# A change to a kernel

A Trainium2 kernel in raw Bass. Each change is traced through the code before it is run; then its result is given, and at the end why.

## The inputs

The reference program's inputs, by name, type and shape:

~~~text
L0_attn_a_x: float32 [16, 256, 128]
L0_attn_a_Wq: float32 [128, 128]
L0_attn_a_bq: float32 [128]
L0_attn_a_Wk: float32 [128, 128]
L0_attn_a_bk: float32 [128]
L0_attn_a_Wv: float32 [128, 128]
L0_attn_a_bv: float32 [128]
L0_attn_b_w_tor: float32 [128, 128]
L0_attn_b_b_tor: float32 [128]
L0_attn_b_in_proj_w: float32 [384, 128]
L0_attn_b_in_proj_b: float32 [384]
L0_attn_b_out_w: float32 [128, 128]
L0_attn_b_out_b: float32 [128]
L0_ffn_Wr: float32 [128, 8]
L0_ffn_Wg: float32 [8, 128, 512]
L0_ffn_Wu: float32 [8, 128, 512]
L0_ffn_Wd: float32 [8, 512, 128]
~~~

## The kernel

This version passes the check below. Parts that the changes do not touch are left out, as marked.

~~~python
from contextlib import ExitStack
import numpy as np
import concourse.bass as bass
from concourse import mybir
F32 = mybir.dt.float32
F32R = mybir.dt.float32r
BF16 = mybir.dt.bfloat16
I32 = mybir.dt.int32
U32 = mybir.dt.uint32
ALU = mybir.AluOpType
ACT = mybir.ActivationFunctionType
X = mybir.AxisListType.X
P = 128
ROWS, POSITIONS, D = 16, 256, 128
TOKENS = ROWS * POSITIONS
TILES = TOKENS // P
HEADS, HD = 16, 8
SCALE = 1.0 / float(np.sqrt(np.float32(HD)))
EPS = 1e-5
BATCH = 4
TB = BATCH * P
BATCHES = TILES // BATCH
SLOTS = 6
STACK = SLOTS * HD
EXPERTS, HIDDEN, TOPK = 8, 512, 2
CHUNKS = HIDDEN // P
DEPTH_SCALE = float(1.0 / np.sqrt(12))
REGION = TOKENS + P
STEPS = 72
SPARE = STEPS - TOPK * TOKENS // P
REGION_ROWS = EXPERTS * REGION + SPARE * P
C_IDENT, C_UPPER, C_BIAS, C_MASK_A, C_MASK_B, C_EXPERT, C_BASE, C_STEP, C_ROOT, C_END = (int(x) for x in np.cumsum(
# ... lines 33 to 40 left out
    turn = (key[None, :] % 16 - p[:, None] % 16) % 16
# ... lines 42 to 52 left out
    def __init__(self, sem, per=1):
        self.sem, self.per = sem, per
    def start(self, eng):
        eng.sem_inc(self.sem, 2 * self.per)
    def wait(self, eng, n, part=None):
        eng.wait_ge(self.sem, n * self.per + (2 * self.per + (self.per if part is None else part)))
    def before(self, eng, n, back):
        eng.wait_ge(self.sem, n * self.per + (3 - back) * self.per)
class Chain:
    def __init__(self, sem, eng, per):
        self.sem, self.eng, self.per = sem, eng, per
        self.count = 0
    def item(self, n):
        self.n, self.count = n, 0
    def link(self, ins):
        ins.then_inc(self.sem, 1)
        self.count += 1
        self.eng.wait_ge(self.sem, self.n * self.per + self.count)
    def close(self):
        assert self.count == self.per, (self.count, self.per)
def settle(k, eng):
    eng.sem_inc(k.idle, 1)
def emptied(eng, sem, n, s, per):
    if s >= 2:
        eng.wait_ge(sem, (n - s % 2) * (per // 2))
def loop(eng, step, first, unroll, passes, end):
    for t in range(first):
        step(t, t)
    if passes:
        with eng.Fori(0, passes) as i:
            for v in range(unroll):
                step(i * unroll + (first + v), first + v)
    for t in range(first + unroll * passes, end):
        step(t, t)
class Kernel:
    pass
def allocate(nc, ctx):
    k = Kernel()
    k.nc = nc
    def sb(name, shape, dt=F32):
        return ctx.enter_context(nc.sbuf_tensor(name, shape, dt))
    k.idle = ctx.enter_context(nc.semaphore("idle"))
    k.used = []
    def sem(name):
        k.used.append(nc.alloc_semaphore(name))
        return k.used[-1]
    k.sem = sem
    k.bank = [ctx.enter_context(nc.psum_tensor(f"bank{i}", [P, 512], F32)) for i in range(8)]
    k.stream = sb("stream", [P, TILES, D])
    k.const = sb("const", [P, C_END])
    k.ident = k.const[:, C_IDENT:C_UPPER]
# ... lines 104 to 112 left out
    k.rows = sb("rows", [P, 3, D])
# ... lines 114 to 121 left out
def setup(k, d):
# ... lines 123 to 125 left out
    TORUS, Q, K, V = 2, 3, 4, 5
    with ExitStack() as ctx:
        sb = lambda name, shape: ctx.enter_context(nc.sbuf_tensor(f"setup_{name}", shape, F32))
# ... lines 129 to 139 left out
        def _(sp):
            for r in range(3):
                sp.dma_start(k.rows[:, r, :], d.rows[r:r + 1, :].to_broadcast([P, D])).then_inc(loaded, 16)
            for dst, src in fixed:
                sp.dma_start(dst, src).then_inc(loaded, 16)
            sp.wait_ge(staged, 1)
            for j in range(SPARE):
                sp.dma_start(d.routed[EXPERTS * REGION + j * P:EXPERTS * REGION + (j + 1) * P, :],
                             k.zeros[:, :]).then_inc(cleared, 16)
            sp.wait_ge(loaded, 16 * (len(fixed) + 3))
            sp.wait_ge(cleared, 16 * SPARE)
        @block.tensor
        def _(pe):
            pe.wait_ge(staged, 2)
            nc.tensor.matmul(psF[:, 0:3 * D], raw[:, TORUS, :], raw[:, Q:V + 1, :], start=True, stop=True)
            for j, w in enumerate((Q, K)):
                nc.tensor.matmul(psB[:, j:j + 1], raw[:, w, :], cols[:, TORUS:TORUS + 1], start=True, stop=True)
            nc.tensor.matmul(psB[:, P:2 * P], spread[:, :], raw[:, V, :], start=True, stop=True).then_inc(folded, 1)
        @block.vector
        def _(dve):
            nc.vector.memset(k.ones[:, :], 1.0)
            nc.vector.memset(k.zeros[:, :], 0.0).then_inc(staged, 1)
            dve.wait_ge(loaded, 16 * (len(fixed) + 3))
            nc.vector.tensor_copy(spread[:, :], cols[:, TORUS:TORUS + 1].to_broadcast([P, P])).then_inc(staged, 1)
            nc.vector.tensor_copy(k.upper[:, :], k.const[:, C_UPPER:C_BIAS])
            nc.vector.tensor_scalar(whole[:, 0, :], raw[:, 0, :], SCALE, None, ALU.mult)
            nc.vector.tensor_copy(whole[:, 1, :], raw[:, 1, :])
            nc.vector.tensor_scalar(k.cols[:, 0:1], cols[:, 0:1], SCALE, None, ALU.mult)
            nc.vector.tensor_copy(k.cols[:, 1:2], cols[:, 1:2])
            dve.wait_ge(folded, 1)
            nc.vector.tensor_scalar(whole[:, 2, :], psF[:, 0:D], SCALE, None, ALU.mult)
            nc.vector.tensor_copy(whole[:, 3, :], psF[:, D:2 * D]).then_inc(whole_ready, 1)
            nc.vector.tensor_copy(k.wv[1][:, :], psF[:, 2 * D:3 * D])
            nc.vector.tensor_tensor(k.rows[:, 1, :], k.rows[:, 1, :], psB[:, P:2 * P], ALU.add)
            nc.vector.tensor_scalar(k.cols[:, 2:3], psB[:, 0:1], cols[:, Q:Q + 1], SCALE, ALU.add, ALU.mult)
            nc.vector.tensor_tensor(k.cols[:, 3:4], psB[:, 1:2], cols[:, K:K + 1], ALU.add)
            dve.wait_ge(whole_ready, 1)
            nc.vector.tensor_copy(k.split[:, :, 0, :], whole[:, :, :]).then_inc(whole_ready, 1)
            dve.wait_ge(whole_ready, 2)
            nc.vector.tensor_tensor(k.split[:, :, 1, :], whole[:, :, :], k.split[:, :, 0, :].bitcast(F32), ALU.subtract)
# ... lines 180 to 205 left out
def project(k, d, half):
# ... lines 207 to 209 left out
    sem = lambda name, per=1: Signal(k.sem(f"proj_{tag}_{name}"), per)
    normed, turned, copied, high, low = (sem(x) for x in ("normed", "turned", "copied", "high", "low"))
# ... lines 212 to 221 left out
    FIRST, END = 4, BATCHES + 3
    PASSES = (BATCHES - FIRST) // 2
    assert EXPERTS == BATCHES
    with ExitStack() as ctx:
        sb = lambda name, shape, dt=F32: ctx.enter_context(nc.sbuf_tensor(f"proj_{tag}_{name}", shape, dt))
        hi = [sb(f"hi{u}", [P, TB], F32R) for u in range(2)]
        lo = [sb(f"lo{u}", [P, TB], F32R) for u in range(2)]
# ... lines 229 to 235 left out
        def _(sp):
            def step(n, s):
                if prepare and s < EXPERTS:
                    if s >= 2:
                        weights_low.before(sp, n, 2)
                        settle(k, sp)
                    for j, w in enumerate((d.wg, d.wu)):
                        sp.dma_start(stage[s % 2][:, j, :], w[bass.ds(n, 1), :, :].rearrange("a c h -> (a c) h"))\
                            .then_inc(staged[s % 2], 16)
                if 2 <= s < BATCHES + 2:
                    m, u = n - 2, s % 2
                    v_out.wait(sp, m)
                    sp.dma_start(d.v[bass.ds(m * TB, TB), :].rearrange("(t p) c -> p t c", p=P), v[u][:, :, :]).then_inc(stored[u], 16)
                if s >= 3:
                    m, u = n - 3, (s - 3) % 2
                    part2.wait(sp, m)
                    part1.wait(sp, m)
                    for side in range(2):
                        for a in range(2):
                            sp.dma_start(d.parts[side, bass.ds(m, 1), a].rearrange("m j e h t -> (m e h) j t"),
                                         parts[u][64 * a:64 * (a + 1), :, side, :]).then_inc(stored[u], 16)
            loop(sp, step, FIRST, 2, PASSES, END)
            if prepare:
                sp.dma_start(k.wd[:, :, :, :], d.wd.rearrange("e (j p) c -> p e j c", p=P)).then_inc(wd_loaded, 16)
                sp.wait_ge(wd_loaded, 16)
            for u in range(2):
                sp.wait_ge(stored[u], 16 * stores * BATCHES // 2)
        @block.vector
        def _(dve):
            chain = Chain(chain_sem, dve, 1)
            for x in (moments, normed, high, rest1, weights_low):
                x.start(dve)
            def step(n, s):
                if 1 <= s < BATCHES + 1:
                    normalise(k, dve, n - 1, (s - 1) % 2, k.stream, moments, rooted, normed,
                              lambda: turned.before(dve, n - 1, 2))
                if s < BATCHES:
                    chain.item(n)
                    measure(k, chain, n, s % 2, k.stream, moments)
                    chain.close()
                if 2 <= s < BATCHES + 2:
                    m, u = n - 2, s % 2
                    part2.before(dve, m, 2)
                    part1.before(dve, m, 2)
                    for side, ps in enumerate((psq, psk)):
                        part0.wait(dve, m, side + 1)
                        nc.vector.scalar_tensor_tensor(rest[u][:, side, :], ps[u][:, :], bias(side), parts[u][:, 0, side, :],
                                                       ALU.add, ALU.subtract).then_inc(rest1.sem, 1)
                if 1 <= s < BATCHES + 1:
                    m, u = n - 1, (s - 1) % 2
                    copied.wait(dve, m)
                    q_ready.before(dve, m, 2)
                    k_ready.before(dve, m, 2)
                    nc.vector.tensor_copy(hi[u][:, :], k.xT[u][:, :]).then_inc(high.sem, 1)
                if prepare and s < EXPERTS:
                    weights_high.wait(dve, n)
                    nc.vector.tensor_tensor(k.wgu[:, bass.ds(n, 1), :, 1, :].rearrange("p a j h -> p (a j) h"), stage[s % 2][:, :, :],
                                            k.wgu[:, bass.ds(n, 1), :, 0, :].rearrange("p a j h -> p (a j) h").bitcast(F32),
                                            ALU.subtract).then_inc(weights_low.sem, 1)
            loop(dve, step, FIRST, 2, PASSES, END)
        @block.scalar
        def _(act):
            for x in (copied, part0, v_out, part1, weights_high):
                x.start(act)
            def step(n, s):
                if s >= 3:
                    m, u = n - 3, (s - 3) % 2
                    rest1.wait(act, m)
                    nc.scalar.activation(parts[u][:, 1, :, :], rest[u][:, :, :], ACT.Copy).then_inc(part1.sem, 1)
                project_side = lambda side, ps, ready: (
                    ready.wait(act, n - 2),
                    emptied(act, stored[s % 2], n - 2, s - 2, 16 * stores),
                    nc.scalar.activation(parts[s % 2][:, 0, side, :], ps[s % 2][:, :], ACT.Identity, bias=bias(side))
                    .then_inc(part0.sem, 1))
                if 2 <= s < BATCHES + 2:
                    project_side(0, psq, q_ready)
                if 1 <= s < BATCHES + 1:
                    m, u = n - 1, (s - 1) % 2
                    turned.wait(act, m)
                    low.before(act, m, 2)
                    v_ready.before(act, m, 2)
                    nc.scalar.activation(k.xT[u][:, :], psT[u][:, :], ACT.Copy).then_inc(copied.sem, 1)
                if 2 <= s < BATCHES + 2:
                    project_side(1, psk, k_ready)
                    v_ready.wait(act, n - 2)
                    nc.scalar.activation(v[s % 2][:, :, :].rearrange("p t c -> p (t c)"), psv[s % 2][:, :], ACT.Copy).then_inc(v_out.sem, 1)
                if prepare and s < EXPERTS:
                    act.wait_ge(staged[s % 2], (n - s % 2) * 16 + 32)
                    nc.scalar.activation(k.wgu[:, bass.ds(n, 1), :, 0, :].rearrange("p a j h -> p (a j) h"), stage[s % 2][:, :, :],
                                         ACT.Copy).then_inc(weights_high.sem, 1)
            loop(act, step, FIRST, 2, PASSES, END)
        @block.gpsimd
        def _(pool):
            for x in (rooted, low, part2):
                x.start(pool)
            def step(n, s):
                if s < BATCHES:
                    root_of_variance(k, pool, n, s % 2, moments, rooted)
                if s >= 3:
                    m, u = n - 3, (s - 3) % 2
                    part1.wait(pool, m)
                    nc.gpsimd.tensor_tensor(parts[u][:, 2, :, :], rest[u][:, :, :], parts[u][:, 1, :, :], ALU.subtract).then_inc(part2.sem, 1)
                if 1 <= s < BATCHES + 1:
                    m, u = n - 1, (s - 1) % 2
                    high.wait(pool, m)
                    q_ready.before(pool, m, 2)
                    k_ready.before(pool, m, 2)
                    nc.gpsimd.tensor_tensor(lo[u][:, :], k.xT[u][:, :], hi[u][:, :].bitcast(F32), ALU.subtract).then_inc(low.sem, 1)
            loop(pool, step, FIRST, 2, PASSES, END)
        @block.tensor
        def _(pe):
            for x in (turned, q_ready, k_ready, v_ready):
                x.start(pe)
            def step(n, s):
                if 2 <= s < BATCHES + 2:
                    m, u = n - 2, s % 2
                    high.wait(pe, m)
                    low.wait(pe, m)
                    part0.before(pe, m, 2)
                    rest1.before(pe, m, 2)
                    for w, (ps, ready) in enumerate(((psq, q_ready), (psk, k_ready))):
                        for j, (a, b) in enumerate(((0, hi), (1, hi), (0, lo))):
                            last = nc.tensor.matmul(ps[u][:, :], k.split[:, 2 * half + w, a, :], b[u][:, :], start=j == 0, stop=j == 2)
                        last.then_inc(ready.sem, 1)
                if 1 <= s < BATCHES + 1:
                    m, u = n - 1, (s - 1) % 2
                    normed.wait(pe, m)
                    copied.before(pe, m, 2)
                    for t in range(BATCH):
                        last = nc.tensor.transpose(psT[u][:, t * P:(t + 1) * P], k.norm_x[u][:, t, :], k.ident)
                    last.then_inc(turned.sem, 1)
                if 2 <= s < BATCHES + 2:
                    m, u = n - 2, s % 2
                    copied.wait(pe, m)
                    v_out.before(pe, m, 2)
                    for t in range(BATCH):
                        last = nc.tensor.matmul(psv[u][:, t * D:(t + 1) * D], k.xT[u][:, t * P:(t + 1) * P],
                                                k.wv[half][:, :], start=True, stop=True)
                    last.then_inc(v_ready.sem, 1)
            loop(pe, step, FIRST, 2, PASSES, END)
def attend(k, d, half):
# ... lines 377 to 385 left out
    sem = lambda name, per=1: Signal(k.sem(f"att_{tag}_{name}"), per)
    scored, shifted, risen = sem("scored"), sem("shifted"), sem("risen")
    turned, turned_copied = sem("turned"), sem("turned_copied", 2)
# ... lines 389 to 398 left out
    with ExitStack() as ctx:
        sb = lambda name, shape, dt=F32: ctx.enter_context(nc.sbuf_tensor(f"att_{tag}_{name}", shape, dt))
# ... lines 401 to 412 left out
        def scores(u, a):
            return psS[u][a][:, 0:rounds * blk].rearrange("p (h c) -> p h c", c=blk)
        @block.sync
        def _(sp):
            def step(m, s):
                v = s % 2
                if s >= 2:
                    sp.wait_ge(scored.sem, m * BATCH + (2 - BATCH))
                    sp.wait_ge(values.sem, m * BATCH + (2 - BATCH))
                at = bass.ds(m * TB, TB)
                for a in range(2):
                    q_part, k_part = (d.parts[side, bass.ds(m, 1), a].rearrange("m j e h t -> (m j) e (h t)") for side in range(2))
                    for j, (slot, many) in enumerate(((0, 3), (3, 2), (5, 1))):
                        to = slice(64 * a + slot * HD, 64 * a + (slot + many) * HD)
                        sp.dma_start(qs[v][to, :, :], q_part[j:j + 1].to_broadcast([many, HD, rounds * TB])).then_inc(loaded[v], 16)
                        sp.dma_start(ks[v][to, :, :], k_part[0:many]).then_inc(loaded[v], 16)
                for g in range(group):
                    src = d.v[at, :].rearrange("(b q) c -> q b c", q=blk)
                    sp.dma_start(vd[v][blk * g:blk * (g + 1), :, :], src).then_inc(loaded[v], 16)
            loop(sp, step, 2, 2, BATCHES // 2 - 1, BATCHES)
        def batch_loaded(eng, n, s):
            eng.wait_ge(loaded[s // BATCH % 2], (n - s % 8) * (2 * loads) + 16 * loads)
        @block.gpsimd
        def _(pool):
            for x in (values, summed, based):
                x.start(pool)
            for u in range(2):
                for a in range(2):
                    for b in range(nb):
                        nc.gpsimd.tensor_copy(vx[u][:, b, a, :, HD],
                                              mask.rearrange("p (h e) -> p h e", e=HD)[:, :, 0])
            chain = Chain(pool_sem, pool, 1)
            def step(n, s):
                if s < TILES:
                    batch_loaded(pool, n, s)
                    mixed.before(pool, n, 2)
                    for a in range(2):
                        for b in range(nb):
                            vb = vd[s // BATCH % 2][:, (s % BATCH) * nb + b, :].rearrange("p (h a e) -> p a h e", a=2, e=HD)
                            last = nc.gpsimd.tensor_tensor(vx[s % 2][:, b, a, :, 0:HD], vb[:, a],
                                                           mask.rearrange("p (h e) -> p h e", e=HD), ALU.mult)
                    last.then_inc(values.sem, 1)
                if s >= 2 and s - 2 < TILES:
                    m, u = n - 2, s % 2
                    tile = k.stream[:, bass.ds(m, 1), :].rearrange("p a c -> p (a c)")
                    even.wait(pool, m)
                    if second:
                        back.before(pool, m, 2)
                        nc.gpsimd.tensor_tensor(mix[u][:, :], mix[u][:, :], k.rows[:, 1, :], ALU.add).then_inc(summed.sem, 1)
                        mapped_added.before(pool, m, 2)
                        settle(k, pool)
                        nc.gpsimd.tensor_tensor(base[u][:, :], tile, k.rows[:, 2, :], ALU.add).then_inc(based.sem, 1)
                    else:
                        chain.item(m)
                        settle(k, pool)
                        chain.link(nc.gpsimd.tensor_tensor(base[u][:, :], tile, k.rows[:, 0, :], ALU.add))
                        settle(k, pool)
                        nc.gpsimd.tensor_tensor(tile, mix[u][:, :], base[u][:, :], ALU.add).then_inc(summed.sem, 1)
            loop(pool, step, 8, 8, TILES // 8 - 1, TILES + 2)
        @block.tensor
        def _(pe):
            for x in (scored, turned, mixed, back, mapped):
                x.start(pe)
            def score(n, s):
                batch_loaded(pe, n, s)
                shifted.before(pe, n, 2)
                settle(k, pe)
                u, v = s % 2, s // BATCH % 2
                for h in range(rounds):
                    for a in range(2):
                        for b in range(nb):
                            at = slice((s % BATCH) * P + b * blk, (s % BATCH) * P + (b + 1) * blk)
                            rows = slice(64 * a, 64 * a + STACK)
                            last = nc.tensor.matmul(psS[u][a][b * blk:(b + 1) * blk, h * blk:(h + 1) * blk],
                                                    qs[v][rows, h, at], ks[v][rows, h, at], start=True, stop=True,
                                                    tile_position=(64 * a, b * blk))
                last.then_inc(scored.sem, 1)
            def mixing(n, s):
                u = s % 2
                turned_copied.wait(pe, n)
                values.wait(pe, n)
                even.before(pe, n, 1)
                flat = lambda b, i: vx[u][:, b, :, :, :].rearrange("p a h e -> p (a h e)")[
                    :, i * group * (HD + 1):(i + 1) * group * (HD + 1)]
                for b in range(nb):
                    for i in range(turns):
                        last = nc.tensor.matmul(psO[b * blk:(b + 1) * blk, i * group * (HD + 1):(i + 1) * group * (HD + 1)],
                                                probT[u][:, i, b * blk:(b + 1) * blk], flat(b, i), start=True, stop=True,
                                                tile_position=(0, b * blk))
                last.then_inc(mixed.sem, 1)
            def turn(n, s):
                u = s % 2
                risen.wait(pe, n)
                turned_copied.before(pe, n, 1)
                for i in range(turns):
                    last = nc.tensor.transpose(psP[i // 4][:, (i % 4) * P:(i % 4 + 1) * P],
                                               prob[u][:, i * group:(i + 1) * group, :].rearrange("p h c -> p (h c)"), k.ident)
                last.then_inc(turned.sem, 1)
            def turn_back(n, s):
                summed.wait(pe, n)
                back_copied.before(pe, n, 1)
                mapped_added.before(pe, n, 1)
                nc.tensor.transpose(psE[:, 0:P], mix[s % 2][:, :], k.ident).then_inc(back.sem, 1)
            def map_out(n, s):
                back_copied.wait(pe, n)
                nc.tensor.matmul(psE[:, P:2 * P], mixT[s % 2][:, :], k.wout[:, :], start=True, stop=True).then_inc(mapped.sem, 1)
            def step(n, s):
                if s < TILES:
                    score(n, s)
                if second and 3 <= s < TILES + 3:
                    turn_back(n - 3, s - 3)
                if 2 <= s < TILES + 2:
                    mixing(n - 2, s - 2)
                if 1 <= s < TILES + 1:
                    turn(n - 1, s - 1)
                if second and 3 <= s < TILES + 3:
                    map_out(n - 3, s - 3)
            loop(pe, step, 8, 8, TILES // 8 - 1, TILES + 3)
# ... lines 531 to 578 left out
            def step(n, s):
                if s < TILES:
                    soften(n, s)
                if s >= TILES:
                    chain.item(n)
                if 2 <= s < TILES + 2:
                    divide(n - 2, s - 2)
                for _ in range(chain.per - chain.count):
                    dve.sem_inc(chain_sem, 1)
                if second and 3 <= s < TILES + 3:
                    add_map(n - 3, s - 3)
            loop(dve, step, 8, 8, TILES // 8 - 1, TILES + 3)
        @block.scalar
        def _(act):
            for x in (risen, turned_copied, back_copied):
                x.start(act)
            def step(n, s):
                if s < TILES:
                    shifted.wait(act, n)
                    nc.scalar.activation(prob[s % 2][:, :, :], prob[s % 2][:, :, :], ACT.Exp).then_inc(risen.sem, 1)
                if second and 3 <= s < TILES + 3:
                    m, u = n - 3, (s - 3) % 2
                    back.wait(act, m)
                    nc.scalar.activation(mixT[u][:, :], psE[:, 0:P], ACT.Copy).then_inc(back_copied.sem, 1)
                if 1 <= s < TILES + 1:
                    m, u = n - 1, (s - 1) % 2
                    turned.wait(act, m)
                    mixed.before(act, m, 2)
                    half_turns = turns // 2
                    for j in range(2):
                        b, c = (j, 0) if turns == 8 else (0, j * half_turns * P)
                        nc.scalar.activation(probT[u][:, j * half_turns:(j + 1) * half_turns, :].rearrange("p i t -> p (i t)"),
                                             psP[b][:, c:c + half_turns * P], ACT.Copy).then_inc(turned_copied.sem, 1)
            loop(act, step, 8, 8, TILES // 8 - 1, TILES + 3)
def route(k, d, layer):
    nc = k.nc
    tag = "ab"[layer]
    sem = lambda name, per=1: Signal(k.sem(f"route_{tag}_{name}"), per)
    normed, turned, copied, moments, rooted = sem("normed"), sem("turned"), sem("copied"), sem("moments"), sem("rooted", 2)
# ... lines 618 to 622 left out
    per_batch = TOPK * BATCH
    psT = [k.bank[0], k.bank[1]]
    psL, psR, psC = k.bank[2], k.bank[3], k.bank[4]
    with ExitStack() as ctx:
        sb = lambda name, shape, dt=F32: ctx.enter_context(nc.sbuf_tensor(f"route_{tag}_{name}", shape, dt))
# ... lines 628 to 634 left out
        both = [sb(f"both{u}", [P, BATCH, EXPERTS], BF16) for u in range(2)]
# ... lines 636 to 648 left out
        shift = sb("shift", [P, EXPERTS])
        past = sb("past", [1, STEPS, EXPERTS])
        jump = sb("jump", [P, EXPERTS])
        far = sb("far", [1, STEPS, EXPERTS])
        row_f = sb("row_f", [1, STEPS])
        expert_f = sb("expert_f", [1, STEPS])
        block = ctx.enter_context(nc.Block())
        @block.sync
        def _(sp):
            def step(n, s):
                u = s % 2
                at = bass.ds(n * TB, TB)
                sp.dma_start(d.kept[at, :].rearrange("(t p) c -> p t c", p=P),
                             k.stream[:, bass.ds(n * BATCH, BATCH), :]).then_inc(kept[u], 16)
            loop(sp, step, 0, 2, BATCHES // 2, BATCHES)
            sp.wait_ge(table_sem, 1)
            for e in range(EXPERTS):
                end = sp.value_load(count_i[0:1, e:e + 1], min_val=0, max_val=TOKENS)
                sp.dma_start(d.routed[bass.ds(end + e * REGION, P), :], k.zeros[:, :]).then_inc(tails, 16)
            sp.wait_ge(settled, 1)
            sp.dma_start(d.route.rearrange("(t p) c -> p t c", p=P), records[:, :, 0:4]).then_inc(tails, 16)
            sp.wait_ge(tails, 16 * (EXPERTS + 1))
            for u in range(2):
                sp.wait_ge(kept[u], 16 * BATCHES // 2)
        @block.gpsimd
        def _(pool):
            rooted.start(pool)
            def step(n, s):
                u = s % 2
                root_of_variance(k, pool, n, u, moments, rooted)
                if isinstance(n, int) and n == 0:
                    return
                send(n - 1, s - 1)
            def send(n, s):
                u = s % 2
                placed.wait(pool, n)
                settle(k, pool)
                for t in range(BATCH):
                    for j in range(TOPK):
                        pool.indirect_dma_start(
                            d.routed[:, :], bass.IndirectOffsetOnAxis(ap=place[u][:, t, j:j + 1], axis=0),
                            k.norm_x[u][:, t, :], None).then_inc(sent[u], 16)
            loop(pool, step, 2, 2, (BATCHES - 2) // 2, BATCHES)
            send(BATCHES - 1, BATCHES - 1)
            for u in range(2):
                pool.wait_ge(sent[u], 16 * per_batch * BATCHES // 2)
        @block.tensor
        def _(pe):
            for x in (turned, logits, ranked):
                x.start(pe)
            def step(n, s):
                u = s % 2
                normed.wait(pe, n)
                copied.before(pe, n, 2)
                for t in range(BATCH):
                    last = nc.tensor.transpose(psT[u][:, t * P:(t + 1) * P], k.norm_x[u][:, t, :], k.ident)
                last.then_inc(turned.sem, 1)
                copied.wait(pe, n)
                read.before(pe, n, 1)
                for t in range(BATCH):
                    last = nc.tensor.matmul(psL[:, t * EXPERTS:(t + 1) * EXPERTS], k.xT[u][:, t * P:(t + 1) * P],
                                            k.wr[:, :], start=True, stop=True)
                last.then_inc(logits.sem, 1)
                picked.wait(pe, n)
                placed.before(pe, n, 1)
                for t in range(BATCH):
                    out = psR[:, t * EXPERTS:(t + 1) * EXPERTS]
                    nc.tensor.matmul(out, k.upper[:, :], both[u][:, t, :], start=True, stop=False)
                    for e in range(t):
                        nc.tensor.matmul(out, k.ones[:, :], both[u][:, e, :], start=False, stop=False)
                    last = nc.tensor.matmul(out, k.ones[:, :], seen[u][:, :], start=False, stop=True)
                last.then_inc(ranked.sem, 1)
            loop(pe, step, 0, 2, BATCHES // 2, BATCHES)
            placed.wait(pe, BATCHES - 1)
            nc.tensor.matmul(psC[:, 0:EXPERTS], k.ones[:, :], seen[BATCHES % 2][:, :], start=True, stop=True).then_inc(totals, 1)
        @block.scalar
        def _(act):
            for x in (copied, risen):
                x.start(act)
            def step(n, s):
                u = s % 2
                turned.wait(act, n)
                logits.before(act, n, 2)
                nc.scalar.activation(k.xT[u][:, :], psT[u][:, :], ACT.Copy).then_inc(copied.sem, 1)
                gap.wait(act, n)
                placed.before(act, n, 2)
                nc.scalar.activation(rise[u][:, :], less[u][:, :], ACT.Exp).then_inc(risen.sem, 1)
            loop(act, step, 0, 2, BATCHES // 2, BATCHES)
        @block.vector
        def _(dve):
# ... lines 739 to 744 left out
            def step(n, s):
                u = s % 2
                chain.item(n)
                measure(k, chain, n, u, k.stream, moments)
                normalise(k, dve, n, u, k.stream, moments, rooted, normed,
                          lambda: emptied(dve, sent[u], n, s, 16 * per_batch))
                logits.wait(dve, n)
                ins = nc.vector.tensor_copy(logit[u][:, :, :], psL[:, 0:BATCH * EXPERTS].rearrange("p (t e) -> p t e", e=EXPERTS))
                ins.then_inc(read.sem, 1)
                read.wait(dve, n)
                settle(k, dve)
                for t in range(BATCH):
                    last = nc.vector.max(top[u][:, t, :], logit[u][:, t, :])
                chain.link(last)
                settle(k, dve)
                for t in range(BATCH):
                    last = nc.vector.max_index(index[u][:, t, :], top[u][:, t, :], logit[u][:, t, :])
                chain.link(last)
                risen.before(dve, n, 2)
                nc.vector.tensor_tensor(less[u][:, :], top[u][:, :, 1], top[u][:, :, 0], ALU.subtract).then_inc(gap.sem, 1)
                chain.link(nc.vector.tensor_copy(record[u][:, :, 4:6], index[u][:, :, 0:TOPK]))
                chain.link(nc.vector.tensor_tensor(
                    hot[u][:, :, :, :], record[u][:, :, 4:6].unsqueeze(3).to_broadcast([P, BATCH, TOPK, EXPERTS]),
                    number.unsqueeze(1).unsqueeze(1).to_broadcast([P, BATCH, TOPK, EXPERTS]), ALU.is_equal))
                ranked.before(dve, n, 2)
                chain.link(nc.vector.tensor_tensor(both[u][:, :, :], hot[u][:, :, 0, :], hot[u][:, :, 1, :], ALU.add))
                nc.vector.tensor_reduce(four[u][:, :], both[u][:, :, :].rearrange("p t e -> p e t"), X, ALU.add).then_inc(picked.sem, 1)
                risen.wait(dve, n)
                chain.link(nc.vector.tensor_scalar(total[u][:, :], rise[u][:, :], 1.0, None, ALU.add))
                ranked.before(dve, n, 1)
                picked.wait(dve, n)
                nc.vector.tensor_tensor(seen[1 - u][:, :], seen[u][:, :], four[u][:, :], ALU.add)
                chain.link(nc.vector.reciprocal(total[u][:, :], total[u][:, :]))
                chain.link(nc.vector.tensor_scalar(record[u][:, :, 2], total[u][:, :], DEPTH_SCALE, None, ALU.mult))
                nc.vector.tensor_tensor(record[u][:, :, 3], record[u][:, :, 2], rise[u][:, :], ALU.mult)
                ranked.wait(dve, n)
                chain.link(nc.vector.tensor_tensor(
                    rank[u][:, :, :], psR[:, 0:BATCH * EXPERTS].rearrange("p (t e) -> p t e", e=EXPERTS),
                    base.unsqueeze(1).to_broadcast([P, BATCH, EXPERTS]), ALU.add))
                chain.link(nc.vector.tensor_tensor(
                    spot[u][:, :, :, :], hot[u][:, :, :, :],
                    rank[u][:, :, :].unsqueeze(2).to_broadcast([P, BATCH, TOPK, EXPERTS]), ALU.mult))
                chain.link(nc.vector.tensor_reduce(record[u][:, :, 0:TOPK], spot[u][:, :, :, :], X, ALU.add))
                nc.vector.tensor_copy(records[:, bass.ds(n * BATCH, BATCH), :], record[u][:, :, :])
                last = nc.vector.tensor_copy(place[u][:, :, :], record[u][:, :, 0:TOPK])
                last.then_inc(placed.sem, 1)
                chain.close()
            loop(dve, step, 2, 2, BATCHES // 2 - 1, BATCHES)
            links = [0]
            def then(ins):
                ins.then_inc(table_sem, 1)
                links[0] += 1
                dve.wait_ge(table_sem, links[0])
            dve.wait_ge(totals, 1)
            then(nc.vector.tensor_copy(count_i[:, :], psC[:, 0:EXPERTS]))
            then(nc.vector.tensor_scalar(tiles_i[:, :], count_i[:, :], P - 1, None, ALU.add))
            then(nc.vector.tensor_scalar(tiles_i[:, :], tiles_i[:, :], 7, None, ALU.arith_shift_right))
            then(nc.vector.tensor_copy(tiles_f[:, :], tiles_i[:, :]))
            nc.vector.tensor_scalar(jump[:, :], tiles_f[:, :], -float(P), float(REGION), ALU.mult, ALU.add)
            then(nc.vector.tensor_tensor_scan(upto[:, :], tiles_f[:, :], k.zeros[:, 0:EXPERTS], 0.0, ALU.add, ALU.add))
            steps = k.const[0:1, C_STEP:C_ROOT]
            wide = [1, STEPS, EXPERTS]
            then(nc.vector.tensor_tensor(past[:, :, :], steps.unsqueeze(2).to_broadcast(wide),
                                         upto[0:1, :].unsqueeze(1).to_broadcast(wide), ALU.is_ge))
            then(nc.vector.tensor_tensor(far[:, :, :], past[:, :, :], jump[0:1, :].unsqueeze(1).to_broadcast(wide), ALU.mult))
            nc.vector.tensor_reduce(row_f[:, :], far[:, :, :], X, ALU.add)
            then(nc.vector.tensor_reduce(expert_f[:, :], past[:, :, :], X, ALU.add))
            then(nc.vector.scalar_tensor_tensor(row_f[:, :], steps, float(P), row_f[:, :], ALU.mult, ALU.add))
            nc.vector.tensor_copy(k.table[:, :, 0], row_f[:, :])
            nc.vector.tensor_scalar(k.table[:, :, 1], expert_f[:, :], float(EXPERTS - 1), None, ALU.min)
            then(nc.vector.tensor_tensor(shift[:, :], upto[:, :], tiles_f[:, :], ALU.subtract))
            then(nc.vector.scalar_tensor_tensor(shift[:, :], shift[:, :], float(P), base, ALU.mult, ALU.subtract))
            whole = [P, TILES * TOPK, EXPERTS]
            for j in range(TOPK):
                last = nc.vector.tensor_tensor(
                    hots[:, j * TILES:(j + 1) * TILES, :], records[:, :, 4 + j].unsqueeze(2).to_broadcast([P, TILES, EXPERTS]),
                    number.unsqueeze(1).to_broadcast([P, TILES, EXPERTS]), ALU.is_equal)
            then(last)
            then(nc.vector.tensor_tensor(hots[:, :, :], hots[:, :, :], shift[:, :].unsqueeze(1).to_broadcast(whole), ALU.mult))
            then(nc.vector.tensor_reduce(moves[:, :], hots[:, :, :], X, ALU.add))
            for j in range(TOPK):
                last = nc.vector.tensor_tensor(records[:, :, j], records[:, :, j], moves[:, j * TILES:(j + 1) * TILES], ALU.add)
            last.then_inc(settled, 1)
def experts(k, d, layer):
    nc = k.nc
    tag = "ab"[layer]
    sem = lambda name, per=1: Signal(k.sem(f"moe_{tag}_{name}"), per)
    turned, high, low, gated, upped, glowing, hidden = (sem(x) for x in ("turned", "high", "low", "gated", "upped", "glowing", "hidden"))
    crossed, crossed_copied, downed, out_ready = sem("crossed"), sem("crossed_copied"), sem("downed"), sem("out_ready")
    loaded = [k.sem(f"moe_{tag}_loaded{u}") for u in range(2)]
    stored = [k.sem(f"moe_{tag}_stored{u}") for u in range(2)]
    psG, psU = k.bank[0:2], k.bank[2:4]
    psH, psX, psY = k.bank[4], k.bank[5], k.bank[6]
    FIRST, PASSES = 3, (STEPS - 4) // 2
    with ExitStack() as ctx:
        sb = lambda name, shape, dt=F32: ctx.enter_context(nc.sbuf_tensor(f"moe_{tag}_{name}", shape, dt))
        rows = [sb(f"rows{u}", [P, D]) for u in range(2)]
        hi = [sb(f"hi{u}", [P, P], F32R) for u in range(2)]
        lo = [sb(f"lo{u}", [P, P], F32R) for u in range(2)]
        glow = [sb(f"glow{u}", [P, HIDDEN]) for u in range(2)]
        hid = [sb(f"hid{u}", [P, HIDDEN]) for u in range(2)]
        hidT = [sb(f"hidT{u}", [P, HIDDEN]) for u in range(2)]
        out = [sb(f"out{u}", [P, D]) for u in range(2)]
        block = ctx.enter_context(nc.Block())
        @block.sync
        def _(sp):
            def step(n, s):
                u = s % 2
                row = sp.value_load(k.table[0:1, bass.ds(n, 1), 0:1].rearrange("p a c -> p (a c)"), min_val=0, max_val=REGION_ROWS - P)
                if s >= 2:
                    turned.before(sp, n, 2)
                sp.dma_start(rows[u][:, :], d.routed[bass.ds(row, P), :]).then_inc(loaded[u], 16)
            loop(sp, step, FIRST, 2, PASSES, STEPS)
        @block.gpsimd
        def _(pool):
            def step(n, s):
                u = s % 2
                out_ready.wait(pool, n)
                settle(k, pool)
                pool.dma_start(d.expert[bass.ds(n * P, P), :], out[u][:, :]).then_inc(stored[u], 16)
            loop(pool, step, FIRST, 2, PASSES, STEPS)
            for u in range(2):
                pool.wait_ge(stored[u], 16 * STEPS // 2)
        @block.tensor
        def _(pe):
            for x in (turned, gated, upped, crossed, downed):
                x.start(pe)
            def turn(n, s):
                u = s % 2
                pe.wait_ge(loaded[u], (n - s % 2) * 8 + 16)
                low.before(pe, n, 1)
                nc.tensor.transpose(psX[:, 0:P], rows[u][:, :], k.ident).then_inc(turned.sem, 1)
            def up(n, s):
                u = s % 2
                e = pe.value_load(k.table[0:1, bass.ds(n, 1), 1:2].rearrange("p a c -> p (a c)"), min_val=0, max_val=EXPERTS - 1)
                w = lambda j, part: k.wgu[:, bass.ds(e, 1), j, part, :].rearrange("p a c -> p (a c)")
                high.wait(pe, n)
                low.wait(pe, n)
                for j, (ps, free, done) in enumerate(((psG, glowing, gated), (psU, hidden, upped))):
                    free.before(pe, n, 2)
                    for i, (x, part) in enumerate(((hi, 0), (hi, 1), (lo, 0))):
                        last = nc.tensor.matmul(ps[u][:, :], x[u][:, :], w(j, part), start=i == 0, stop=i == 2)
                    last.then_inc(done.sem, 1)
            def cross(n, s):
                u = s % 2
                hidden.wait(pe, n)
                crossed_copied.before(pe, n, 1)
                for c in range(CHUNKS):
                    last = nc.tensor.transpose(psH[:, c * P:(c + 1) * P], hid[u][:, c * P:(c + 1) * P], k.ident)
                last.then_inc(crossed.sem, 1)
            def down(n, s):
                u = s % 2
                e = pe.value_load(k.table[0:1, bass.ds(n, 1), 1:2].rearrange("p a c -> p (a c)"), min_val=0, max_val=EXPERTS - 1)
                crossed_copied.wait(pe, n)
                out_ready.before(pe, n, 1)
                for c in range(CHUNKS):
                    last = nc.tensor.matmul(psY[:, 0:D], hidT[u][:, c * P:(c + 1) * P],
                                            k.wd[:, bass.ds(e, 1), c, :].rearrange("p a c -> p (a c)"),
                                            start=c == 0, stop=c == CHUNKS - 1)
                last.then_inc(downed.sem, 1)
            turn(0, 0)
            def step(n, s):
                if s < STEPS:
                    up(n, s)
                if s >= 1:
                    down(n - 1, s - 1)
                if s + 1 < STEPS:
                    turn(n + 1, s + 1)
                if s < STEPS:
                    cross(n, s)
            loop(pe, step, FIRST, 2, PASSES, STEPS + 1)
        @block.scalar
        def _(act):
            for x in (high, glowing, crossed_copied):
                x.start(act)
            def halve(n, s):
                u = s % 2
                turned.wait(act, n)
                upped.before(act, n, 2)
                nc.scalar.activation(hi[u][:, :], psX[:, 0:P], ACT.Copy).then_inc(high.sem, 1)
            halve(0, 0)
            def step(n, s):
                u = s % 2
                gated.wait(act, n)
                hidden.before(act, n, 2)
                nc.scalar.activation(glow[u][:, :], psG[u][:, :], ACT.Silu).then_inc(glowing.sem, 1)
                if s + 1 < STEPS:
                    halve(n + 1, s + 1)
                crossed.wait(act, n)
                downed.before(act, n, 2)
                nc.scalar.activation(hidT[u][:, :], psH[:, :], ACT.Copy).then_inc(crossed_copied.sem, 1)
            loop(act, step, FIRST, 2, PASSES, STEPS)
        @block.vector
        def _(dve):
            for x in (low, hidden, out_ready):
                x.start(dve)
            def halve(n, s):
                u = s % 2
                high.wait(dve, n)
                upped.before(dve, n, 2)
                nc.vector.tensor_tensor(lo[u][:, :], psX[:, 0:P], hi[u][:, :].bitcast(F32), ALU.subtract).then_inc(low.sem, 1)
            def give(n, s):
                u = s % 2
                downed.wait(dve, n)
                emptied(dve, stored[u], n, s, 16)
                nc.vector.tensor_copy(out[u][:, :], psY[:, 0:D]).then_inc(out_ready.sem, 1)
            halve(0, 0)
            def step(n, s):
                u = s % 2
                if s < STEPS:
                    upped.wait(dve, n)
                    glowing.wait(dve, n)
                    crossed.before(dve, n, 2)
                    nc.vector.tensor_tensor(hid[u][:, :], psU[u][:, :], glow[u][:, :], ALU.mult).then_inc(hidden.sem, 1)
                if s + 1 < STEPS:
                    halve(n + 1, s + 1)
                if s >= 1:
                    give(n - 1, s - 1)
            loop(dve, step, FIRST, 2, PASSES, STEPS + 1)
def combine(k, d, layer):
    nc = k.nc
    tag = "ab"[layer]
    last_layer = layer == 1
    sem = lambda name, per=1: Signal(k.sem(f"join_{tag}_{name}"), per)
    placed, first, joined = sem("placed"), sem("first"), sem("joined")
    loaded = [k.sem(f"join_{tag}_loaded{u}") for u in range(4)]
    fetched = [k.sem(f"join_{tag}_fetched{u}") for u in range(4)]
    stored = [k.sem(f"join_{tag}_stored{u}") for u in range(4)]
    by_position = lambda ap, n: ap.rearrange("(s b) c -> b s c", s=ROWS)[bass.ds(n * (P // ROWS), P // ROWS), :, :]
    with ExitStack() as ctx:
        sb = lambda name, shape, dt=F32: ctx.enter_context(nc.sbuf_tensor(f"join_{tag}_{name}", shape, dt))
        kept = [sb(f"kept{u}", [P, D]) for u in range(4)]
        record = [sb(f"record{u}", [P, 4]) for u in range(4)]
        place = [sb(f"place{u}", [P, TOPK], U32) for u in range(4)]
        got = [sb(f"got{u}", [P, TOPK, D]) for u in range(4)]
        block = ctx.enter_context(nc.Block())
        @block.sync
        def _(sp):
            def step(n, s):
                u = s % 4
                if last_layer:
                    at = bass.ds(n * P, P)
                    src = [(kept[u], d.kept[at, :]), (record[u], d.route[at, :])]
                else:
                    src = [(kept[u], by_position(d.kept, n)), (record[u], by_position(d.route, n))]
                if s >= 4:
                    sp.wait_ge(joined.sem, n - 1)
                if last_layer and s >= 4:
                    sp.wait_ge(stored[u], (n - s % 4) * 4)
                for dst, ap in src:
                    sp.dma_start(dst[:, :], ap).then_inc(loaded[u], 16)
            loop(sp, step, 4, 4, (TILES - 4) // 4, TILES)
        if last_layer:
            @block.scalar
            def _(act):
                def step(n, s):
                    u = s % 4
                    joined.wait(act, n)
                    act.dma_start(by_position(d.out, n), kept[u][:, :]).then_inc(stored[u], 16)
                loop(act, step, 0, 4, TILES // 4, TILES)
                for u in range(4):
                    act.wait_ge(stored[u], 16 * TILES // 4)
        @block.gpsimd
        def _(pool):
            def step(n, s):
                u = s % 4
                placed.wait(pool, n)
                if s >= 4:
                    pool.wait_ge(joined.sem, n - 1)
                settle(k, pool)
                for j in range(TOPK):
                    pool.indirect_dma_start(got[u][:, j, :], None, d.expert[:, :],
                                            bass.IndirectOffsetOnAxis(ap=place[u][:, j:j + 1], axis=0)).then_inc(fetched[u], 16)
            loop(pool, step, 4, 4, (TILES - 4) // 4, TILES)
        @block.vector
        def _(dve):
            for x in (placed, first, joined):
                x.start(dve)
            def ready(n, s):
                u = s % 4
                dve.wait_ge(loaded[u], (n - s % 4) * 8 + 32)
                nc.vector.tensor_copy(place[u][:, :], record[u][:, 0:TOPK]).then_inc(placed.sem, 1)
            def join(n, s):
                u = s % 4
                dve.wait_ge(fetched[u], (n - s % 4) * 8 + 32)
                nc.vector.scalar_tensor_tensor(kept[u][:, :], got[u][:, 0, :], record[u][:, 2:3], kept[u][:, :],
                                               ALU.mult, ALU.add).then_inc(first.sem, 1)
                first.wait(dve, n)
                to = kept[u][:, :] if last_layer else k.stream[:, bass.ds(n, 1), :].rearrange("p a c -> p (a c)")
                nc.vector.scalar_tensor_tensor(to, got[u][:, 1, :], record[u][:, 3:4], kept[u][:, :],
                                               ALU.mult, ALU.add).then_inc(joined.sem, 1)
            def step(n, s):
                if s < TILES:
                    ready(n, s)
                if s >= 2:
                    join(n - 2, s - 2)
            loop(dve, step, 4, 4, (TILES - 4) // 4, TILES + 2)
def finish(k):
    k.nc.clear_and_free_semaphores(k.used)
    k.used = []
    k.nc.all_engine_barrier()
# ... lines 1046 to 1055 left out
_P = "L0_attn_a_", "L0_attn_b_", "L0_ffn_"
def kernel(**inputs):
# ... lines 1058 to 1062 left out
    E_ = D
# ... lines 1064 to 1066 left out
    given = {
# ... lines 1068 to 1070 left out
        "cols": _np.stack([order(a["bq"]), order(a["bk"]), b["b_tor"], order(bq), order(bk)], axis=1),
        "rows": _np.stack([a["bv"], bv, b["out_b"]]),
        "wg": f["Wg"], "wu": f["Wu"], "wd": f["Wd"],
        "const": constants(),
# ... lines 1075 to 1078 left out
    for name, v in given.items():
        v = _np.ascontiguousarray(v)
        arrays[f"in_{name}"] = v
        ap[name] = nc.dram_tensor(f"in_{name}", v.shape, _mybir.dt.from_np(v.dtype), kind="ExternalInput").ap()
    d.x, d.w_split, d.wout, d.wr, d.cols, d.rows = (ap[n] for n in ("x", "w_split", "wout", "wr", "cols", "rows"))
    d.wv, d.wg, d.wu, d.wd, d.const = ap["wv"], ap["wg"], ap["wu"], ap["wd"], ap["const"]
    scratch = lambda name, shape, dt: nc.dram_tensor(name, shape, dt).ap()
    d.parts = scratch("parts", (2, BATCHES, 2, 3, HD, HEADS // 2, TB), BF16)
    d.v = scratch("v_rows", (TOKENS, D), F32)
    d.routed = scratch("routed", (REGION_ROWS, D), F32)
    d.expert = scratch("expert_out", (STEPS * P, D), F32)
    d.kept = scratch("kept", (TOKENS, D), F32)
    d.route = scratch("route", (TOKENS, 4), F32)
    d.out = nc.dram_tensor("out", (TOKENS, D), _mybir.dt.float32, kind="ExternalOutput").ap()
# ... lines 1093 to 1096 left out
~~~

## The check

Each version is built for the chip and then run in the instruction-level simulator with its race detector on. The run must end, and the outputs must be finite and agree with the reference within bounds. A version can fail by a data race, a semaphore race, a deadlock, NaN or inf, wrong values, a read of memory that it has not written, or a refusal by the build. The simulator fills memory that was never written with NaN and refuses most reads of bytes that still belong to an earlier tile.

## Change 1, to the kernel above

~~~diff
--- before.py
+++ after.py
@@ -834,8 +834,8 @@
     loaded = [k.sem(f"moe_{tag}_loaded{u}") for u in range(2)]
     stored = [k.sem(f"moe_{tag}_stored{u}") for u in range(2)]
     psG, psU = k.bank[0:2], k.bank[2:4]
-    psH, psX, psY = k.bank[4], k.bank[5], k.bank[6]
-    FIRST, PASSES = 3, (STEPS - 4) // 2
+    psH, psX, psY = k.bank[4], k.bank[5:7], k.bank[7]
+    FIRST, PASSES = 4, (STEPS - 6) // 2
     with ExitStack() as ctx:
         sb = lambda name, shape, dt=F32: ctx.enter_context(nc.sbuf_tensor(f"moe_{tag}_{name}", shape, dt))
         rows = [sb(f"rows{u}", [P, D]) for u in range(2)]
@@ -872,8 +872,8 @@
             def turn(n, s):
                 u = s % 2
                 pe.wait_ge(loaded[u], (n - s % 2) * 8 + 16)
-                low.before(pe, n, 1)
-                nc.tensor.transpose(psX[:, 0:P], rows[u][:, :], k.ident).then_inc(turned.sem, 1)
+                low.before(pe, n, 2)
+                nc.tensor.transpose(psX[u][:, 0:P], rows[u][:, :], k.ident).then_inc(turned.sem, 1)
             def up(n, s):
                 u = s % 2
                 e = pe.value_load(k.table[0:1, bass.ds(n, 1), 1:2].rearrange("p a c -> p (a c)"), min_val=0, max_val=EXPERTS - 1)
@@ -903,16 +903,17 @@
                                             start=c == 0, stop=c == CHUNKS - 1)
                 last.then_inc(downed.sem, 1)
             turn(0, 0)
+            turn(1, 1)
             def step(n, s):
                 if s < STEPS:
                     up(n, s)
-                if s >= 1:
-                    down(n - 1, s - 1)
-                if s + 1 < STEPS:
-                    turn(n + 1, s + 1)
-                if s < STEPS:
-                    cross(n, s)
-            loop(pe, step, FIRST, 2, PASSES, STEPS + 1)
+                if 1 <= s < STEPS + 1:
+                    cross(n - 1, s - 1)
+                if s + 2 < STEPS:
+                    turn(n + 2, s)
+                if s >= 2:
+                    down(n - 2, s)
+            loop(pe, step, FIRST, 2, PASSES, STEPS + 2)
         @block.scalar
         def _(act):
             for x in (high, glowing, crossed_copied):
@@ -921,19 +922,22 @@
                 u = s % 2
                 turned.wait(act, n)
                 upped.before(act, n, 2)
-                nc.scalar.activation(hi[u][:, :], psX[:, 0:P], ACT.Copy).then_inc(high.sem, 1)
+                nc.scalar.activation(hi[u][:, :], psX[u][:, 0:P], ACT.Copy).then_inc(high.sem, 1)
             halve(0, 0)
-            def step(n, s):
-                u = s % 2
-                gated.wait(act, n)
-                hidden.before(act, n, 2)
-                nc.scalar.activation(glow[u][:, :], psG[u][:, :], ACT.Silu).then_inc(glowing.sem, 1)
-                if s + 1 < STEPS:
-                    halve(n + 1, s + 1)
-                crossed.wait(act, n)
-                downed.before(act, n, 2)
-                nc.scalar.activation(hidT[u][:, :], psH[:, :], ACT.Copy).then_inc(crossed_copied.sem, 1)
-            loop(act, step, FIRST, 2, PASSES, STEPS)
+            halve(1, 1)
+            def step(n, s):
+                if s < STEPS:
+                    gated.wait(act, n)
+                    hidden.before(act, n, 2)
+                    nc.scalar.activation(glow[s % 2][:, :], psG[s % 2][:, :], ACT.Silu).then_inc(glowing.sem, 1)
+                if s >= 1:
+                    m, u = n - 1, (s - 1) % 2
+                    crossed.wait(act, m)
+                    downed.before(act, m, 2)
+                    nc.scalar.activation(hidT[u][:, :], psH[:, :], ACT.Copy).then_inc(crossed_copied.sem, 1)
+                if s + 2 < STEPS:
+                    halve(n + 2, s)
+            loop(act, step, FIRST, 2, PASSES, STEPS + 1)
         @block.vector
         def _(dve):
             for x in (low, hidden, out_ready):
@@ -942,7 +946,7 @@
                 u = s % 2
                 high.wait(dve, n)
                 upped.before(dve, n, 2)
-                nc.vector.tensor_tensor(lo[u][:, :], psX[:, 0:P], hi[u][:, :].bitcast(F32), ALU.subtract).then_inc(low.sem, 1)
+                nc.vector.tensor_tensor(lo[u][:, :], psX[u][:, 0:P], hi[u][:, :].bitcast(F32), ALU.subtract).then_inc(low.sem, 1)
             def give(n, s):
                 u = s % 2
                 downed.wait(dve, n)
@@ -951,16 +955,16 @@
             halve(0, 0)
             def step(n, s):
                 u = s % 2
+                if s + 1 < STEPS:
+                    halve(n + 1, s + 1)
                 if s < STEPS:
                     upped.wait(dve, n)
                     glowing.wait(dve, n)
                     crossed.before(dve, n, 2)
                     nc.vector.tensor_tensor(hid[u][:, :], psU[u][:, :], glow[u][:, :], ALU.mult).then_inc(hidden.sem, 1)
-                if s + 1 < STEPS:
-                    halve(n + 1, s + 1)
-                if s >= 1:
-                    give(n - 1, s - 1)
-            loop(dve, step, FIRST, 2, PASSES, STEPS + 1)
+                if s >= 2:
+                    give(n - 2, s - 2)
+            loop(dve, step, FIRST, 2, PASSES, STEPS + 2)
 def combine(k, d, layer):
     nc = k.nc
     tag = "ab"[layer]
~~~

### Trace

1. The diff, hunk by hunk.
 - Banks: `psX` becomes `k.bank[5:7]` and `psY` becomes `k.bank[7]`. `FIRST` becomes 4 and `PASSES` (72-6)//2 = 33.
 - `turn`: waits `low.before(pe, n, 2)` and writes `psX[u]`.
 - PE: `turn(1, 1)` is added to the prologue. Step is `up(n)`, `cross(n-1)`, `turn(n+2, s)`, `down(n-2, s)`, ending at 74.
 - ACT: `halve(1, 1)` is added. Step is glow n, hidT n-1, `halve(n+2)`, ending at 73.
 - DVE: low reads `psX[u]`. Step is `halve(n+1)`, hid n, `give(n-2)`, ending at 74.

2. Trip counts. `loop` runs 0..3, then n = 4+2i+v for 33 passes (4..69), then 70 up to the end. SP and Pool end at 71, PE and DVE at 73, ACT at 72. In the loop s is 4 or 5, so s%2 matches n%2. The in-loop `s + 2 < STEPS` is always true. The largest n is 69, giving `turn(71)` and `halve(71)`, the last legal item. At s=70 the guard is 72 < 72, false. DVE `halve(n+1)` runs statically at s=70 for item 71 and stops at 71. `cross` covers 0..71 (s = 1..72), `down` covers 0..71 (s = 2..73), hidT 0..71, and `give` 0..71. Every item is produced exactly once.

3. Does `give(n - 2, s - 2)` keep its `emptied` wait inside the loop? `emptied` acts only for s >= 2. In-loop s-2 is 2 or 3, so it acts. For item 2 the wait is (2-0)*8 = 16, meaning store 0 landed. For item 71 it is 70*8 = 560 = 35*16, and the odd items 1..69 number 35. FIRST = 4 is what makes this hold; items 0 and 1 need no wait.

4. `turn(n + 2, s)` passes s, not s+2. Only parity is used. Item 6 (n=4, s=4) waits loaded[0] >= 6*8+16 = 64, and items 0, 2, 4, 6 give 4*16 = 64. Item 71 waits 70*8+16 = 576 = 36*16, and there are 36 odd loads. SP reloads `rows[u]` only after `turned.before(sp, n, 2)`, and that turn had waited for its load, so two loads on one semaphore are never in flight together. The Trainium skill's page on DMA warns of exactly that sharing; this chain avoids it.

5. `psX`, now two banks. PE `turn(n+2)` overwrites the bank of item n. The readers of item n are ACT's `hi` copy and DVE's `lo` subtract. The wait `low.before(pe, n+2, 2)` is low >= n+3, which is low of item n complete. DVE issued that low after `high.wait(dve, n)`, and PE also waited high n in `up(n)`. Both reads are over. ACT may read item n+2's bank while DVE reads item n+1's: these are banks 5 and 6, different. Within one item DVE waits for high before reading, so ACT and DVE do not meet on a bank either. The Trainium skill's page on PSUM names read against read in one bank and quadrant as a collision; this wait closes it.

6. Is `hi[u]` overwritten too early, now that ACT runs two ahead? `halve(n+2)` waits `upped.before(act, n+2, 2)`, upped item n. PE's matmuls complete in program order, so `up(n)`'s reads of `hi` for both psG and psU are done. DVE also reads `hi[u]` for low n: PE waited low n before `up(n)`, so upped n implies low n. `lo[u]` in DVE's `halve(n+1)` waits upped n-1, whose matmuls were its last readers. Closed.

7. The other buffers.
 - `hidT[u]`, item n-1: `downed.before(act, m, 2)` is down of n-3, the last reader of that slot.
 - psH, bank 4: `cross(n-1)` waits crossed_copied of n-2.
 - psY, bank 7: `down(n-2)` waits out_ready of n-3. No other printed access in this block touches bank 7, and its first matmul has `start=c == 0`, so old bits do not matter.
 - `hid[u]`: DVE waits crossed n-2.
 - psG and psU: `free.before(pe, n, 2)` gives glowing and hidden n-2.
 - `glow[u]`: ACT waits hidden n-2.
 - Reads of fresh data wait their own item: `crossed.wait(act, m)` with m = n-1, `crossed_copied.wait(pe, n)` inside `down`, `downed.wait(dve, n)` inside `give`.

8. Deadlock at the start. PE turns 0 and 1: low.before values are 1 and 2, met by DVE's start of 2; loads 0 and 1 are issued without a wait. ACT halves 0 and 1: upped.before is 1 and 2, met by PE's start. DVE does low 0 then low 1. PE step 0: `up(0)`, then `turn(2)` needs low 0 and load 2, which needs turned 0. ACT step 0: glow 0, then halve 2 needs turned 2 and upped 0. DVE step 0: hid 0. PE step 1: `up(1)` needs low 1, `cross(0)` needs hidden 0. ACT step 1: hidT 0 needs crossed 0. PE step 2: `cross(1)` needs crossed_copied 0, and `down(0)` needs the same. No cycle.

9. Middle trip n. PE step n needs high n (ACT step n-2), low n, hidden n-1 and out_ready n-3 (DVE step n-1), and crossed_copied n-2 (ACT step n-1). ACT step n needs PE's gated n, crossed n-1 and turned n+2, all in PE step n, plus downed n-3 from PE step n-1. DVE step n needs high n+1 (ACT step n-1), upped n, glowing n and downed n-2. ACT step n-1 never needs PE step n: its latest need is turned n+1, in PE step n-1. DVE step n-1 needs glowing n-1, which precedes ACT's later waits. Every edge goes backward or to an earlier place in the same step.

10. Last trips. PE step 72: `cross(71)` needs hidden 71 (DVE step 71) and crossed_copied 70 (ACT step 71); `down(70)`. ACT step 72: hidT 71. PE step 73: `down(71)` needs crossed_copied 71 and out_ready 70 (DVE step 72). DVE step 73 gives 71. Pool's final waits of 16*36 per semaphore are met by 36 stores each.

11. Same-engine neighbours and legality. DVE's low, hid and out write different tensors and none reads another's output, so no back-to-back hazard appears. On ACT, `glow`, `hidT` and `hi` are likewise independent. Each DVE instruction has at most one PSUM input. `value_load` in `down` uses n-2, in range 0..71. All eight banks already exist, and no SBUF is added. Each semaphore is still incremented by one producer, in order.

12. Weighing. No fault was found in values, order or counts. The riskiest new access is ACT's `halve(n+2)` overwriting `hi[u]` while DVE's low n might read it; `upped.before(act, n, 2)`, through `low.wait(pe, n)`, closes it. Residual risk is in builder behaviour with the changed dynamic indices and in hidden lines (build, allocate). The forecast is a pass.

Verdict before the run: it passes the check (chance of passing: 91 in 100).

### Result

The version passed the check.

## Why change 1 passed

A near version failed with a data race:

~~~text
PsumBankConflict: PSUM bank conflict (core 0): PE WRITE(bank5) and the earlier Activation READ(bank5) both use PSUM bank 5, partitions 0-31, and nothing orders them: the earlier instruction is Activation instruction #161 and engine PE is only synchronized with Activation instructions through #160.
Prior Instruction I-5012 : ACT Activation wait:S[moe_a_upped]>=1 out=[dt.float32r@moe_a_hi0_set:[[128, 128], [1, 128]]] in=[dt.float32@bank5_set:[[512, 128], [1, 128]], 0, 1, 0] func=ActivationFunctionType.Copy  update:S[moe_a_high]++1
[cut]
~~~

From that version to this one:

~~~diff
--- before.py
+++ after.py
@@ -835,5 +835,5 @@
     stored = [k.sem(f"moe_{tag}_stored{u}") for u in range(2)]
     psG, psU = k.bank[0:2], k.bank[2:4]
-    psH, psX, psY = k.bank[4], k.bank[5], k.bank[6]
+    psH, psX, psY = k.bank[4], k.bank[5:7], k.bank[7]
     FIRST, PASSES = 4, (STEPS - 6) // 2
     with ExitStack() as ctx:
@@ -874,5 +874,5 @@
                 pe.wait_ge(loaded[u], (n - s % 2) * 8 + 16)
                 low.before(pe, n, 2)
-                nc.tensor.transpose(psX[:, u * P:(u + 1) * P], rows[u][:, :], k.ident).then_inc(turned.sem, 1)
+                nc.tensor.transpose(psX[u][:, 0:P], rows[u][:, :], k.ident).then_inc(turned.sem, 1)
             def up(n, s):
                 u = s % 2
@@ -923,5 +923,5 @@
                 turned.wait(act, n)
                 upped.before(act, n, 2)
-                nc.scalar.activation(hi[u][:, :], psX[:, u * P:(u + 1) * P], ACT.Copy).then_inc(high.sem, 1)
+                nc.scalar.activation(hi[u][:, :], psX[u][:, 0:P], ACT.Copy).then_inc(high.sem, 1)
             halve(0, 0)
             halve(1, 1)
@@ -947,5 +947,5 @@
                 high.wait(dve, n)
                 upped.before(dve, n, 2)
-                nc.vector.tensor_tensor(lo[u][:, :], psX[:, u * P:(u + 1) * P], hi[u][:, :].bitcast(F32), ALU.subtract).then_inc(low.sem, 1)
+                nc.vector.tensor_tensor(lo[u][:, :], psX[u][:, 0:P], hi[u][:, :].bitcast(F32), ALU.subtract).then_inc(low.sem, 1)
             def give(n, s):
                 u = s % 2
~~~

The riskiest place is `psX`. `turn` runs two items ahead, and its `low.before(pe, n, 2)` protects only the item two back. For item 1 that is `low` >= 2, already met by DVE's `start` of 2, so PE may transpose item 1 while ACT still copies item 0.

The near version put both items in bank 5 at `psX[:, u * P:(u + 1) * P]`. Its message names an ACT read into `moe_a_hi0` with `moe_a_upped` >= 1, which fits item 0, and a PE write to bank 5. The pair is likely `halve(0, 0)` and `turn(1, 1)`, since the PE instruction is not named. The columns differ but the bank is the same. The rule comes from the message and from the Trainium skill's PSUM page: accesses by two engines to one bank and quadrant must be ordered, even at disjoint columns.

Here `psX` is `k.bank[5:7]` and each access uses `psX[u][:, 0:P]`, so adjacent items use banks 5 and 6. When item n+2 returns to item n's bank, `low` >= n+3 proves `lo` n done. DVE issued it after `high.wait(dve, n)`, so both readers are finished. `psY` moves to `k.bank[7]`. The kernel before the change used one bank, protected by `low.before(pe, n, 1)`. The chip itself was not run.

The trace in hindsight. Step 5 decided it: adjacent items lie in banks 5 and 6, and the wait of `low` >= n+3 covers the return to a bank. Steps 6 and 7 close `hi`, `lo` and the remaining buffers, and steps 8 to 10 the order of waits. Recounted: 33 passes cover 4 to 69, item 71 waits 576 on `loaded` and 560 on `stored`. The pass settles, for the simulator, step 12's doubt about the left-out lines and the changed dynamic indices.

To carry over. When a transpose is made to run one item further ahead of its readers, give the items in flight separate PSUM banks, not separate columns of one bank, and check that the wait two items back covers every reader of the reused bank.
